# A change to a kernel

A Trainium2 kernel in raw Bass. Each change is traced through the code before it is run; then its result is given, and at the end why.

## The inputs

From the reference program:

~~~python
kernel_name = 'mk_decoder_preln_d2_seqx_r8_f08f6e'
~~~

The reference program's inputs, by name, type and shape:

~~~text
x: float32 [8, 128, 128]
ctx_768: float32 [8, 77, 96]
L0_attn_Wq: float32 [128, 1024]
L0_attn_Wkv: float32 [128, 2048]
L0_attn_Wo: float32 [1024, 128]
L0_attn_bo: float32 [128]
L0_attn_rel_emb: float32 [32, 16]
L0_xattn_Wq: float32 [128, 128]
L0_xattn_bq: float32 [128]
L0_xattn_Wk: float32 [96, 128]
L0_xattn_bk: float32 [128]
L0_xattn_Wv: float32 [96, 128]
L0_xattn_bv: float32 [128]
L0_xattn_Wo: float32 [128, 128]
L0_xattn_bo: float32 [128]
L0_ffn_gate_w: float32 [16, 128]
L0_ffn_expert_bias: float32 [16]
L0_ffn_w_gate: float32 [16, 128, 128]
L0_ffn_w_up: float32 [16, 128, 128]
L0_ffn_w_down: float32 [16, 128, 128]
L0_ffn_shared_gate_w: float32 [128, 128]
L0_ffn_shared_up_w: float32 [128, 128]
L0_ffn_shared_down_w: float32 [128, 128]
L1_attn_Wqkv: float32 [128, 384]
L1_attn_bqkv: float32 [384]
L1_attn_Wout: float32 [128, 128]
L1_attn_bout: float32 [128]
L1_attn_gamma: float32 [128]
L1_attn_beta: float32 [128]
L1_attn_W1: float32 [128, 512]
L1_attn_b1: float32 [512]
L1_attn_W2: float32 [512, 128]
L1_attn_b2: float32 [128]
L1_xattn_Wq: float32 [128, 128]
L1_xattn_bq: float32 [128]
L1_xattn_Wk: float32 [96, 128]
L1_xattn_bk: float32 [128]
L1_xattn_Wv: float32 [96, 128]
L1_xattn_bv: float32 [128]
L1_xattn_Wo: float32 [128, 128]
L1_xattn_bo: float32 [128]
L1_ffn_Wg: float32 [128, 8]
L1_ffn_W1: float32 [8, 128, 512]
L1_ffn_b1: float32 [8, 512]
L1_ffn_W2: float32 [8, 512, 128]
L1_ffn_b2: float32 [8, 128]
~~~

## The kernel

This version passes the check below. Parts that the changes do not touch are left out, as marked.

~~~python
from contextlib import ExitStack
import numpy as np
import concourse.bass as bass
from concourse import mybir
F32 = mybir.dt.float32
BF16 = mybir.dt.bfloat16
F32R = mybir.dt.float32r
ALU = mybir.AluOpType
ACT = mybir.ActivationFunctionType
AX = mybir.AxisListType.X
P = 128
B = 8
T = B * P
# ... lines 14 to 19 left out
CKV = 96
# ... lines 21 to 23 left out
FF = 512
# ... lines 25 to 62 left out
    earlier = (np.arange(P)[:, None] < np.arange(P)[None, :]).astype(np.float32)
# ... lines 64 to 79 left out
def keep_busy(pe, bank, tables, count):
    pick, ident_bf = tables[:2]
    for _ in range(count):
        pe.matmul(bank[:, 0:4 * P], ident_bf[0:CKV, :], pick[:, 0:4, :], start=True, stop=True)
def program(nc, a, out, scratch, spread0):
# ... lines 85 to 95 left out
    xn_all = sb("xn_all", [P, B, P])
    xnT_all = sb("xnT_all", [P, T])
    consts = sb("consts", [P, 2 * P + 2 * H + E1 + HG])
    ident = consts[:, 0:P]
# ... lines 100 to 114 left out
    earlier = sb("earlier", [P, P], BF16)
# ... lines 116 to 124 left out
    tables = (pick, ident_bf, earlier, ones, gate_w, ebias, wg, b2, x_done, routing)
# ... lines 126 to 130 left out
    stats_done, mv_done, rstd_done, normed, turn_done, copied = (
# ... lines 132 to 134 left out
    ln = {"stats_done": stats_done, "mv_done": mv_done, "rstd_done": rstd_done, "normed": normed, "turn_done": turn_done,
          "copied": copied, "ld_rest": ld_rest}
    HB = B // 2
# ... lines 138 to 150 left out
    def attention0():
        SC = float(DH0) ** -0.5
        GROUPS = 4 * B
        BLOCK = 4
        TURN, PV, DOWN, ADD, NORM = 2, 3, 4, 5, 6
        HT = HB * P
# ... lines 157 to 161 left out
        LATE = {GROUPS // 2 + NORM: range(0, HB)} | {GROUPS + NORM - 3 + b: range(HB + b, HB + b + 1) for b in range(HB)}
# ... lines 163 to 187 left out
        with ExitStack() as st:
# ... lines 189 to 214 left out
            sbk = ps("score", (P, 2, 512))
            tb = [ps(f"turn{j}", (P, HG, P)) for j in range(2)]
            pvf = ps("pv")
# ... lines 218 to 233 left out
            ln = {n: sem("n1_" + n) for n in ("made", "rstd", "xn")}
# ... lines 235 to 277 left out
            def _(pe):
# ... lines 279 to 297 left out
                def fill(k_):
                    what, j, of = fills[k_]
                    bank = fb[k_ % 2]
# ... lines 301 to 303 left out
                    else:
                        pe.wait_ge(copied, k_ + 1)
                    if what == "x":
                        for b in j:
                            pe.wait_ge(ln["xn"], b + 1)
# ... lines 309 to 317 left out
                    else:
                        half, hg = divmod(of, NG)
                        pe.wait_ge(copied, half + 1)
# ... lines 321 to 332 left out
                for n in range(len(fills_at)):
# ... lines 334 to 359 left out
                    if 0 <= g < GROUPS:
                        pe.wait_ge(S["normed"], g + 1)
# ... lines 362 to 387 left out
            def _(act):
# ... lines 389 to 398 left out
                act.activation(relT[:, :], p_rel, ACT.Copy).then_inc(S["rel_out"], 1)
# ... lines 400 to 407 left out
                def bias_out(hg):
                    act.wait_ge(S["ld_bias0" if hg == 0 else "ld_bias1"], 16 if hg == 0 else 16 * (NG - 1))
                    act.activation(free(bias0[:, HG * hg, :], [[P, 2], [2 * P, 2], [1, P]]),
                                   free(reversed0[:, HG * hg, P - 1:P], [[2 * P, 2], [P, 2], [-1, P]]),
                                   ACT.Copy).then_inc(S["bias_out"], 1)
                def fill_out(k_):
                    what, j, of = fills[k_]
                    bank = fb[k_ % 2]
# ... lines 416 to 418 left out
                    if what == "x":
                        width = P * len(j)
                        act.activation(xnT_all[:, P * j[0]:P * j[0] + width], bank[:, 0:width], ACT.Copy).then_inc(S["xT_out"], 1)
                    else:
                        if of >= 2:
                            act.wait_ge(S["scores_done"], BLOCK * (of - 1))
                        act.activation((q if what == "q" else k)[of % 2][:, j, :], bank[:, :], ACT.Copy).then_inc(S["qk_out"], 1)
# ... lines 426 to 430 left out
                for n in range(len(fills_at)):
# ... lines 432 to 443 left out
                    if 0 <= g < GROUPS:
# ... lines 445 to 447 left out
                        act.activation(pT[g % 2][:, :, :], tb[g % 2][:, :, :], ACT.Copy).then_inc(S["turned_out"], 1)
# ... lines 449 to 451 left out
            def _(dve):
# ... lines 453 to 455 left out
                for h in range(2):
# ... lines 457 to 464 left out
                    dve.tensor_scalar(var[:, half], mv[:, half, 1], LN_EPS, None, ALU.add).then_inc(mv_done, 1)
                for b in range(B):
                    dve.wait_ge(rstd_done, b // HB + 1)
                    dve.tensor_scalar(xn_all[:, b, :], x_all[:, b, :], mv[:, b, 0:1], rstd[:, b:b + 1],
                                      ALU.subtract, ALU.mult).then_inc(normed, 1)
# ... lines 470 to 485 left out
                for n in range(len(fills_at)):
                    if n < GROUPS:
# ... lines 488 to 495 left out
                        dve.scalar_tensor_tensor(out=pairs(s[n % 3]), in0=scores(), scalar=SC,
                                                 in1=bias0[:, HG * hg:HG * hg + HG, :].rearrange("p (r c) k -> p r (c k)", r=2),
                                                 op0=ALU.mult, op1=ALU.add).then_inc(S["biased"], 1)
# ... lines 499 to 505 left out
                    if 0 <= g < GROUPS:
# ... lines 507 to 509 left out
                        dve.tensor_tensor(p[g % 3][:, :, :], p[g % 3][:, :, :], free(ri[g % 3][:, :], [[1, HG], [0, P]]),
                                          ALU.mult).then_inc(S["normed"], 1)
# ... lines 512 to 520 left out
                    if 0 <= g < GROUPS and place(g)[2] == NG - 1:
# ... lines 522 to 525 left out
                        dve.tensor_tensor(x_all[:, b, :], yb[:, bb, :], x_all[:, b, :], ALU.add).then_inc(S["x_out"], 1)
                        dve.wait_ge(S["x_out"], b + 1)
                        dve.bn_stats(stats[:, b, :], x_all[:, b, :]).then_inc(ln["made"], 1)
                        dve.wait_ge(ln["made"], 3 * b + 1)
                        dve.bn_aggr(mv[:, b, :], stats[:, b, :]).then_inc(ln["made"], 1)
                        dve.wait_ge(ln["made"], 3 * b + 2)
                        dve.tensor_scalar(var[:, b:b + 1], mv[:, b, 1:2], LN_EPS, None, ALU.add).then_inc(ln["made"], 1)
                    g = n - NORM
                    if 0 <= g < GROUPS and place(g)[2] == NG - 1:
                        _, half, _, bb = place(g)
                        b = HB * half + bb
                        dve.wait_ge(ln["rstd"], b + 1)
                        dve.tensor_scalar(xn_all[:, b, :], x_all[:, b, :], mv[:, b, 0:1], rstd[:, b:b + 1],
                                          ALU.subtract, ALU.mult).then_inc(ln["xn"], 1)
            @block.gpsimd
            def _(pool):
# ... lines 542 to 548 left out
                pool.tensor_copy(ident_bf[:, :], ident).then_inc(S["made"], 1)
# ... lines 550 to 557 left out
                pool.wait_ge(normed, B)
                pool.tensor_tensor(x_all[:, :, :], x_all[:, :, :], free(bo_a0, [[0, B], [1, P]]),
                                   ALU.add).then_inc(S["with_bias"], 1)
                pool.tensor_copy(pick[:, :, :].rearrange("p e m -> p (e m)"), pick_f[:, :]).then_inc(S["made"], 1)
                def rstd_of(b):
                    pool.wait_ge(ln["made"], 3 * b + 3)
                    pool.tensor_tensor(rstd[:, b:b + 1], var[:, b:b + 1], eps_pow[:, b:b + 1],
                                       ALU.pow).then_inc(ln["rstd"], 1)
# ... lines 566 to 571 left out
                for b in range(B):
                    rstd_of(b)
    def cross_attention(l, buffers, banks, following, rows_at=None):
        SC = float(DH) ** -0.5
        STEPS = 2 * B
        SLOTS = B + 2
        EXP, TURN, PV = 1, 2, 3
        OUT, BACK, NORM, SLOT, ADD, STATS = PV + 1, PV + 2, PV + 3, PV + 4, PV + 5, PV + 6
# ... lines 580 to 586 stand in the diff
        back = bk[:, :].rearrange("p (h c) -> p h c", c=32)
        SPARE = HG * NKV
        names = ("q_done", "q_out", "scores_done", "scores_read", "max_done", "shifted", "exp_done", "turn_done",
                 "turned_out", "pv_done", "o_out", "back_done", "recip_done", "normed", "slot_done", "oT_out",
                 "y_done", "with_bias", "x_out", "stats_done", "aggr_done", "var_done", "rstd_done", "xn_done",
                 "xT_out", "pv_zeroed")
        if not xsem:
            xsem.update({n: gsem("x_" + n) for n in names})
        S = xsem
        one_layer = {"q_done": 2, "q_out": 2, "with_bias": 1, "pv_zeroed": 1, "slot_done": SLOTS}
        one_layer |= {n: STEPS for n in ("scores_done", "scores_read", "max_done", "shifted", "exp_done",
                                         "turn_done", "turned_out", "pv_done")}
        since = {n: l * one_layer.get(n, B) for n in names}
        bank_read = "scores_read" if l == 0 else "shifted"
        lent = {"y": sbk[0][:, 0, :], "score": [sbk[0][:, 1, :], sbk[1][:, 0, :], sbk[1][:, 1, :]],
                "turn": [tb[:, 0, :], tb[:, 1, :]], "pv": ob[:, :], "back": bk[:, :]}
# ... lines 603 to 606 left out
        def scores(n):
            return sbk[n % 2][:, :, 0:HG * NKV].rearrange("p u (h k) -> p u h k", h=HG)
        def tensor(pe):
            beside, rest = next_tensor(pe)
            def queries(j):
                if l == 0:
# ... lines 613 to 622 stand in the diff
            def scores_of(n):
# ... lines 624 to 634 stand in the diff
                    at = 32 * (2 * (n % 2) + u)
                    mm = pe.matmul(sbk[n % 2][:, u, 0:HG * NKV], q[at:at + 32, P * b:P * b + P],
                                   kblk[l][at:at + 32, b, :], start=True, stop=True)
                mm.then_inc(S["scores_done"], 1)
            def step(n):
                b = batch_at(n, ADD)
                if b is not None:
                    pe.wait_ge(S["oT_out"], since["oT_out"] + b + 1)
                    if n >= STEPS:
                        pe.wait_ge(S["shifted"], since["shifted"] + STEPS)
                    else:
                        pe.wait_ge(S[bank_read], since[bank_read] + n - 1)
                    if b >= 1:
# ... lines 648 to 655 stand in the diff
                k, odd = divmod(n - SLOT, 2)
                if not odd and 0 <= k < SLOTS:
                    if k < B:
                        pe.wait_ge(S["normed"], since["normed"] + k + 1)
                        mm = pe.transpose(bk[:, 0:P], o[k % 2][:, :], ident)
# ... lines 661 to 663 left out
                    if k >= 2:
                        pe.wait_ge(S["xn_done"], since["xn_done"] + k - 1)
                        mm = pe.transpose(bk[:, P:2 * P], xn_all[:, k - 2, :], ident)
                    mm.then_inc(S["slot_done"], 1)
                if n == TURN and l == 0:
                    keep_busy(pe, tb[:, 0, :], tables, 10)
                k = n - TURN
                if 0 <= k < STEPS:
# ... lines 672 to 674 left out
                    for u in range(2):
                        for j in range(HG):
                            mm = pe.transpose(tb[0:NKV, u, P * j:P * j + P], p[k % WEIGHTS][:, u, j, :], ident)
                    mm.then_inc(S["turn_done"], 1)
                k = n - PV
# ... lines 680 to 685 stand in the diff
                        hg = 2 * (k % 2) + u
                        for j in range(HG):
                            mm = pe.matmul(ob[32 * j:32 * j + VW, P * hg:P * hg + P], vx[l][:, b, HG * hg + j, :],
                                           pT[k % KEEP][:, u, P * j:P * j + P], start=True, stop=True)
                    mm.then_inc(S["pv_done"], 1)
                b = batch_at(n, BACK)
# ... lines 692 to 698 stand in the diff
                        pe.wait_ge(S["xT_out"], since["xT_out"] + b - 2)
                    for hg in range(4):
                        mm = pe.transpose(bk[:, P * hg:P * hg + P], oS[b % 2][:, P * hg:P * hg + P], ident)
                    mm.then_inc(S["back_done"], 1)
                if late:
                    scores_of(n)
                beside(n)
            return queries, step, rest
        def scalar(act):
# ... lines 708 to 716 stand in the diff
                if not odd and 0 <= k < SLOTS:
                    act.wait_ge(S["slot_done"], since["slot_done"] + k + 1)
                    if k < B:
                        if k >= 2:
                            act.wait_ge(S["y_done"], since["y_done"] + k - 1)
                        act.activation(oT[k % 2][:, :], bk[:, 0:P], ACT.Copy).then_inc(S["oT_out"], 1)
                    if k >= 2:
                        act.activation(xnT_all[:, P * (k - 2):P * (k - 1)], bk[:, P:2 * P],
                                       ACT.Copy).then_inc(S["xT_out"], 1)
                k = n - EXP
                if 0 <= k < STEPS:
# ... lines 728 to 733 left out
                if 0 <= k < STEPS:
# ... lines 735 to 737 left out
                    act.activation(pT[k % KEEP][:, :, :], tb[0:NKV, :, :], ACT.Copy).then_inc(S["turned_out"], 1)
                b = batch_at(n, OUT)
                if b is not None:
# ... lines 741 to 743 left out
                    act.activation(oS[b % 2][:, :], ob[:, :], ACT.Copy).then_inc(S["o_out"], 1)
                beside(n)
            return queries_out, step, rest
        def vector(dve):
            beside, rest = next_vector(dve)
            def zero():
                dve.memset(ob[:, :], 0.0).then_inc(S["pv_zeroed"], 1)
            def step(n):
# ... lines 752 to 762 left out
                if b is not None:
                    dve.wait_ge(S["y_done"], since["y_done"] + b + 1)
                    dve.wait_ge(S["with_bias"], since["with_bias"] + (1 if l == 0 else b // HB + 1))
                    dve.tensor_tensor(x_all[:, b, :], sbk[n % 2][:, 0, SPARE:SPARE + P], x_all[:, b, :],
                                      ALU.add).then_inc(S["x_out"], 1)
# ... lines 768 to 780 left out
                if b is not None:
# ... lines 782 to 784 left out
                    dve.tensor_scalar(var[:, b:b + 1], mv[:, b, 1:2], LN_EPS, None,
                                      ALU.add).then_inc(S["var_done"], 1)
                b = batch_at(n, NORM)
                if b is not None:
# ... lines 789 to 793 left out
                    dve.tensor_tensor(o[b % 2][:, :].rearrange("p (h d) -> p h d", d=DH), back[:, :, 0:DH],
                                      free(r[:, 0:1], [[1, H], [0, DH]]), ALU.mult).then_inc(S["normed"], 1)
                beside(n)
            return zero, step, rest
        def gpsimd(pool):
            early, rest = next_gpsimd(pool)
            def with_bias(first, count):
                part = x_all[:, first:first + count, :]
                pool.tensor_tensor(part, part, free(bo, [[0, count], [1, P]]), ALU.add).then_inc(S["with_bias"], 1)
            def step(n):
# ... lines 804 to 809 left out
                if b is not None:
# ... lines 811 to 814 left out
                    pool.tensor_scalar(xn_all[:, b, :], x_all[:, b, :], mv[:, b, 0:1], rstd[:, b:b + 1],
                                       ALU.subtract, ALU.mult).then_inc(S["xn_done"], 1)
            return early, with_bias, step, rest
        return (STEPS, STATS, END), next_sync, tensor, scalar, vector, gpsimd
    def chain(st):
        sb, ps, sem = tools(st, "x0_")
        home = sb("home", [P, B * KEYCOLS + 2 * T])
        late = sb("late", [P, 5 * T])
        sbk = [ps(f"score{j}", (P, 2, 512)) for j in range(2)]
        tb = ps("turn", (P, 2, 512))
        ob = ps("pv", (P, 4 * P))
# ... lines 826 to 832 left out
        def first_mixture(lent, x_at):
            sb, _, sem = tools(st, "e0_")
            return mixture0(sb, sem, lent, x_at, spread0, x_all, xnT_all, consts, tables, we_hi, we_lo, we_split, late,
                            second_attention)
        def second_attention(lent, m_at, m_parts):
# ... lines 838 to 843 left out
            def second_mixture(free_keys):
                def placed(lent, x_at):
                    sb, _, sem = tools(st, "m1_")
                    return mixture1(a, sb, sem, lent, x_at, m_at, m_parts, home, late, free_keys, x_all, xnT_all, consts,
# ... lines 848 to 850 left out
            return attention1(a, sb, sem, lent, m_at, home, late, kblk[0], vm, ln, x_all, xn_all, xnT_all,
                              consts, rows, cols, eps_pow, tables, second_cross)
        at_home = carve(home)
        (STEPS, STATS, END), sync, tensor, scalar, vector, gpsimd = cross_attention(
            0, buffers_in(at_home, at_home, at_home, at_home, sb), (sbk, tb, ob, bk), first_mixture)
# ... lines 856 to 905 left out
def split_weights(dve, comb, experts, parts, rest, split, before=0):
# ... lines 907 to 917 left out
def mixture0(sb, sem, banks, x_at, spread, x_all, xnT_all, consts, tables, w_hi, w_lo, w_split, late,
             following):
    ident = consts[:, 0:P]
    _, _, _, _, gate_w, ebias, _, _, _, routing = tables
    HALF = T // 2
    HB = B // 2
# ... lines 924 to 955 left out
    S = {n: sem(n) for n in names} | routing
# ... lines 957 to 983 left out
    def tensor(pe):
# ... lines 985 to 1016 left out
        def down(u):
            e, half = UNITS[u]
            pe.wait_ge(S["lo_done"], u + 1)
            if u == FIRST_OF[1]:
                pe.wait_ge(x_at["xT_out"], B)
            product(yb[half], e, 2, h_hi[u % 2][:, :], h_lo[u % 2][:, :], u == FIRST_OF[half],
                    u == LAST_OF[half]).then_inc(S["y_done"], 1)
# ... lines 1024 to 1066 left out
    def scalar(act):
        next_beside, next_rest = next_scalar(act)
        def x_high(half):
            act.wait_ge(x_at["xT_out"], HB * (half + 1))
            act.activation(x_hi[:, of_half(half)], xnT_all[:, of_half(half)], ACT.Copy).then_inc(S["x_hi_done"], 1)
# ... lines 1072 to 1090 left out
        def high_part(u):
# ... lines 1092 to 1094 left out
            act.activation(h_hi[u % 2][:, :], h[u % 2][:, :], ACT.Copy).then_inc(S["hi_done"], 1)
        def combine_out(half):
            act.wait_ge(S["wT_turned"], half + 1)
            act.activation(wT[:, of_half(half)], rbank[half][0:E0, :], ACT.Copy).then_inc(S["wT_ready"], 1)
        def y_out(half):
            act.wait_ge(S["y_done"], LAST_OF[half] + 1)
            act.activation(yT[half][:, :], yb[half], ACT.Copy).then_inc(S["yT_out"], 1)
# ... lines 1102 to 1144 left out
    def vector(dve):
# ... lines 1146 to 1200 left out
        def add_out(half):
            dve.wait_ge(S["turn_done"], half + 1)
            xp = x_all[:, HB * half:HB * half + HB, :]
            dve.tensor_tensor(xp, rb.rearrange("p (b d) -> p b d", d=P), xp, ALU.add).then_inc(S["added"], 1)
# ... lines 1205 to 1235 left out
def attention1(a, sb, sem, banks, m_at, home, late, old_keys, vm, ln, x_all, xn_all, xnT_all, consts, rows, cols,
               eps_pow, tables, following):
    bout, b2, gamma, beta = (rows[:, k, :] for k in (2, 3, 4, 5))
    ident = consts[:, 0:P]
# ... lines 1240 to 1242 left out
    NF = FF // P
    STEPS = 2 * B
    SPLIT = 512
    GROUPS = [[c for c in CLASSES if c[3] < SPLIT], [c for c in CLASSES if c[3] >= SPLIT]]
# ... lines 1247 to 1255 left out
    HB = B // 2
    HT = HB * P
    wqkv = sb("wqkv", [P, 3 * P])
    wout = sb("wout", [P, P])
    w1 = sb("w1", [P, FF])
    w2 = sb("w2", [P, NF, P])
# ... lines 1262 to 1273 left out
    lent = carve(late)
# ... lines 1275 to 1277 left out
    hT = lent("hT", [P, T])
    beta_b2 = sb("beta_b2", [P, P])
    rl = keys_or_relu[:, 0:NF * T].rearrange("p (f t) -> p f t", f=NF)
# ... lines 1281 to 1284 left out
    ld = ln["ld_rest"]
    def sync(sp):
        sp.dma_start(wqkv[:, :], a["L1_attn_Wqkv"]).then_inc(ld, 16)
        sp.dma_start(wout[:, :], a["L1_attn_Wout"]).then_inc(ld, 16)
        sp.dma_start(w1[:, :], a["L1_attn_W1"]).then_inc(ld, 16)
        sp.dma_start(w2[:, :, :], a["L1_attn_W2"].rearrange("(f p) d -> p f d", p=P)).then_inc(ld, 16)
        def rest():
            x_sync(sp)
        return rest
# ... lines 1294 to 1303 stand in the diff
             "shifted", "exp_done", "turn_done", "turned_out", "pv_done", "normed",
             "oT_done", "oT_out", "y_done", "step", "var_ready", "rstd_ready", "h_ready", "hT_done", "hT_out",
             "up_done", "relu_done", "down_done", "x_ready", "summed", "h_scaled", "xn_done", "xn_turned")
    S = {n: sem(n) for n in names}
    LOADS_SINCE = 16
    NORMS_SINCE = {"mv_done": B + 2, "rstd_done": 2, "normed": B, "turn_done": B, "copied": 2}
    TAIL = m_at["HALF_END"]
    UNITS = m_at["UNITS"]
# ... lines 1312 to 1321 stand in the diff
        return free(t, [[0, HB], [1, P]])
    def tensor(pe):
        x_queries, x_step, x_rest = x_tensor(pe)
        def rows_turned(h):
# ... lines 1326 to 1329 left out
            for b in range(HB * h, HB * h + HB):
                pe.wait_ge(*normed("normed", b + 1))
                mm = pe.transpose(turn_bank[h][:, P * (b % HB):P * (b % HB) + P], xn_all[:, b, :], ident)
            mm.then_inc(ln["turn_done"], HB)
        def queries_and_keys(h):
            pe.wait_ge(*normed("copied", h + 1))
# ... lines 1336 to 1338 left out
            for j in (1, 0):
                pe.matmul(qk_bank[2 * h + j][:, :], wqkv[:, P * j:P * j + P], xnT_all[:, HT * h:HT * h + HT],
                          start=True, stop=True).then_inc(S["qk_done"], 1)
        def values(b):
# ... lines 1343 to 1347 left out
            for h0, nh, at, n_rows in VALUES:
                lhs = xnT_all[:, P * b:P * b + P] if at is None else xk[:, b, at:at + n_rows]
# ... lines 1350 to 1377 left out
        def outputs(n):
            b, g = divmod(n, 2)
            pe.wait_ge(S["turned_out"], n + 1)
            if g == 0:
                pe.wait_ge(S["v_out"], b + 1)
                if b >= 2:
                    pe.wait_ge(S["normed"], b - 1)
                elif b == 1:
# ... lines 1386 to 1390 left out
        def out_turned(h):
            for b in range(HB * h, HB * h + HB):
                pe.wait_ge(S["normed"], b + 1)
                mm = pe.transpose(o_bank[h][:, P * (b % HB):P * (b % HB) + P], o[:, b, :], ident)
# ... lines 1395 to 1401 left out
        def h_turned(h):
            pe.wait_ge(S["h_ready"], h + 1)
            pe.wait_ge(S["oT_out"], h + 1)
            for b in range(HB * h, HB * h + HB):
                mm = pe.transpose(o_bank[h][:, P * (b % HB):P * (b % HB) + P], hh[:, b, :], ident)
            mm.then_inc(S["hT_done"], 1)
        def up(h):
# ... lines 1409 to 1453 stand in the diff
                scores(n)
            if 1 <= n <= STEPS:
                weights_turned(n - 1)
            if n >= 2:
                outputs(n - 2)
        def beside(u):
            if u == TURN_AT:
# ... lines 1461 to 1465 left out
        def rest(last_turned):
            for n in range(EARLY, STEPS + 2):
# ... lines 1468 to 1480 left out
                if n == STEPS:
                    pe.wait_ge(S["shifted"], STEPS)
                    pe.wait_ge(S["v_out"], B)
                    up(0)
            finish()
        return beside, rest
    def scalar(act):
        x_queries_out, x_step, x_rest = x_scalar(act)
# ... lines 1489 to 1494 left out
        def weights_out(n):
# ... lines 1496 to 1498 left out
            if n % 2 == 0:
                act.activation(pT[0][:, :, :], tb[0][:, :, :], ACT.Copy).then_inc(S["turned_out"], 1)
            else:
                act.activation(pT[1][:, 0, :], tb[1][:, 0, :], ACT.Copy)
                act.activation(pT[1][0:80, 1, :], tb[1][0:80, 1, :], ACT.Copy).then_inc(S["turned_out"], 1)
        def out_out(h):
            act.wait_ge(S["oT_done"], h + 1)
            act.activation(oT[:, HT * h:HT * h + HT], o_bank[h][:, :], ACT.Identity,
                           bias=cols[:, 8:9]).then_inc(S["oT_out"], 1)
        def h_out(h):
            act.wait_ge(S["hT_done"], h + 1)
            act.activation(hT[:, HT * h:HT * h + HT], o_bank[h][:, :], ACT.Identity, scale=cols[:, 13:14],
                           bias=cols[:, 14:15]).then_inc(S["hT_out"], 1)
# ... lines 1512 to 1518 stand in the diff
            act.activation(xnT_all[:, HT * h:HT * h + HT], turn_bank[h][:, :], ACT.Copy).then_inc(ln["copied"], 1)
        def queries_and_keys_out(h):
            for k, j in enumerate((1, 0)):
# ... lines 1522 to 1530 stand in the diff
            if u == PROJECT_AT:
                queries_and_keys_out(0)
            if u == UNITS - 1:
                act.preload_act_table(ACT.Exp)
        def rest(last_out):
            for n in range(STEPS + 1):
                if n < STEPS:
# ... lines 1538 to 1545 left out
                    queries_and_keys_out(1)
                if n == OT0:
                    out_out(0)
                if n == HT0:
# ... lines 1550 to 1563 stand in the diff
        x_early, x_with_bias, x_step, x_rest = x_gpsimd(pool)
        def block_keys(b):
            pool.wait_ge(S["qk_out"], 2 * (b // HB) + 1)
            for h0, nh, stride, col in CLASSES:
# ... lines 1568 to 1571 left out
                                   ALU.mult).then_inc(S["kb_done"], 1)
        def rstd_of(k, h):
            at = slice(HB * h, HB * h + HB)
            pool.wait_ge(S["var_ready"], k)
# ... lines 1576 to 1586 stand in the diff
            for b in range(HB):
                ins = pool.tensor_scalar(hh[:, b, :], y[:, b, :], mv[:, b, 0:1], rstd[:, b:b + 1], ALU.subtract, ALU.mult)
# ... lines 1589 to 1602 stand in the diff
        def row_rstd(h):
            at = slice(HB * h, HB * h + HB)
            pool.wait_ge(*normed("mv_done", h + 1))
            pool.tensor_tensor(rstd[:, at], var[:, at], eps_pow[:, at], ALU.pow).then_inc(ln["rstd_done"], 1)
# ... lines 1607 to 1609 left out
        def with_bias(h):
            pool.wait_ge(*normed("turn_done", HB * (h + 1)))
            pool.tensor_tensor(halves(xn_all)[h], halves(xn_all)[h], row(bout), ALU.add).then_inc(S["x_ready"], 1)
        def rest():
# ... lines 1614 to 1621 left out
            for h in range(2):
                pool.tensor_tensor(halves(x_all)[h], halves(x_all)[h], row(beta), ALU.add).then_inc(S["x_ready"], 1)
            pool.tensor_tensor(beta_b2[:, :], beta, b2, ALU.add).then_inc(S["x_ready"], 1)
            second_half_of_stage()
        return beside, rest
    def vector(dve):
        steps = [0]
        x_zero, x_step, x_rest = x_vector(dve)
# ... lines 1630 to 1634 left out
        def shift(n):
            b, g = divmod(n, 2)
            bank = sbk[n % 2]
# ... lines 1638 to 1644 left out
            for h0, nh, keys, c0 in parts:
                steps[0] += 1
                dve.wait_ge(S["step"], steps[0])
                ins = dve.tensor_tensor(free(s[n % 4][:, c0:c0 + nh * keys], [[keys, nh], [1, keys]]),
                                        free(bank[:, c0:c0 + nh * keys], [[keys, nh], [1, keys]]),
# ... lines 1650 to 1652 left out
        def values_out(b):
            dve.wait_ge(S["scores_done"], 2 * b + 2)
            for n_rows, h0, h1 in ((P, 0, 10), (80, 10, 16)):
                src = sbk[1][0:n_rows, V_AT + DH * h0:V_AT + DH * h1].rearrange("p (h d) -> p h d", d=DH)
# ... lines 1657 to 1659 left out
        def normalised(b):
            dve.wait_ge(S["pv_done"], 2 * b + 2)
            own_values(dve.reciprocal(r[:, b % 2, :], ob[b % 2][:, :, DH]))
            dve.tensor_tensor(o[:, b, :].rearrange("p (h d) -> p h d", d=DH), ob[b % 2][:, :, 0:DH],
                              free(r[:, b % 2, :], [[1, H], [0, DH]]), ALU.mult).then_inc(S["normed"], 1)
        def statistics(t, h):
# ... lines 1666 to 1668 left out
            dve.tensor_scalar(var[:, HB * h:HB * h + HB], mv[:, HB * h:HB * h + HB, 1], LN_EPS, None,
                              ALU.add).then_inc(S["var_ready"], 1)
        ys = halves(y)
        def with_y(h):
            dve.wait_ge(S["y_done"], h + 1)
# ... lines 1674 to 1717 stand in the diff
            own_values(*[dve.bn_stats(st6[:, b, :], x_all[:, b, :]) for b in range(first, first + count)])
        def row_variance(h):
            own_values(*[dve.bn_aggr(mv[:, b, :], st6[:, b, :]) for b in range(HB * h, HB * h + HB)])
            dve.tensor_scalar(var[:, HB * h:HB * h + HB], mv[:, HB * h:HB * h + HB, 1], LN_EPS, None,
                              ALU.add).then_inc(ln["mv_done"], 1)
        def row_norm(b):
            dve.wait_ge(*normed("rstd_done", b // HB + 1))
            dve.tensor_scalar(xn_all[:, b, :], x_all[:, b, :], mv[:, b, 0:1], rstd[:, b:b + 1],
                              ALU.subtract, ALU.mult).then_inc(ln["normed"], 1)
        def repeated(h, of):
            dve.wait_ge(*normed("copied", h + 1))
            for reps, stride, keys, at in of:
                dve.tensor_copy(free(xk[:, HB * h, at:at + 1], [[XK, HB], [keys, reps], [1, keys]]),
                                free(xnT_all[:, HT * h:HT * h + 1], [[P, HB], [0, reps], [stride, keys]])).then_inc(
# ... lines 1732 to 1774 left out
def mixture1(a, sb, sem, banks, x_at, m_at, m_parts, home, late, free_keys, x_all, xnT_all, consts, tables, we_hi, we_lo):
    ident = consts[:, 0:P]
    rank = consts[:, 2 * P + 2 * H:2 * P + 2 * H + E1]
    pick, ident_bf, earlier, ones, _, _, wg, b2, x_done, routing = tables
    NF = FF // P
# ... lines 1780 to 1784 left out
    w1 = [raw[j][0] for j in range(2)]
    w2 = [raw[j][1].rearrange("p (f d) -> p f d", f=NF) for j in range(2)]
# ... lines 1787 to 1815 left out
    S = {n: sem(n) for n in names} | routing
# ... lines 1817 to 1833 left out
    def split_expert(pool, e, j, lot, first=False):
        pool.wait_ge(landed[j], 32 * (lot + 1))
        if not first:
            pool.wait_ge(S["h_done"], NF * (2 * (e - 1) + 1 - j))
# ... lines 1838 to 1847 left out
    turned = cb[0][0:CKV, :].bitcast(BF16)
    def sync(sp):
        loads(sp)
        sp.wait_ge(S["y_done"], 1)
        with sp.Fori(1, E1 // 2, 1) as i:
            for j in range(2):
                sp.wait_ge(S["w2_split"], 2 * (2 * i + j - 1))
                load(sp, j, 2 * i + j)
                sp.wait_ge(S["gelu_done"], NF * (4 * i + j - 1))
                load_bias(sp, j, 2 * i + j)
    def tensor(pe):
# ... lines 1859 to 1868 left out
        def hidden(u, f, j, half, first=False):
            part = slice(HALF * half, HALF * half + HALF)
            if not first or u >= 1:
                pe.wait_ge(S["gelu_done"], NF * (u - 1) + f + 1)
# ... lines 1873 to 1889 left out
        def output(u, k, j, expert_splits, first=False, halfway=None):
# ... lines 1891 to 1893 left out
            for f in range(NF):
                if f == NF // 2 and halfway is not None:
                    halfway()
                pe.wait_ge(S["lo_done"], NF * u + f + 1)
# ... lines 1898 to 1900 left out
        def beside(n):
            if n == 16:
                pe.wait_ge(x_at["shifted"], 4 * B)
                pe.transpose(b2_turned, b2[:, :], ident[0:E1, 0:E1]).then_inc(S["b2_done"], 1)
# ... lines 1905 to 1927 left out
        def rest():
# ... lines 1929 to 1934 left out
            pe.wait_ge(S["gelu_done"], 3 * NF + 1)
# ... lines 1936 to 1961 left out
    def scalar(act):
        def x_high(half):
            part = slice(HALF * half, HALF * half + HALF)
            act.wait_ge(x_at["xT_out"], B + 4 * half + 4)
            act.activation(x_hi[:, part], xnT_all[:, part], ACT.Copy).then_inc(S["x_hi_done"], 1)
        def gelu(u, k, j, f):
            act.wait_ge(S["h_done"], NF * u + f + 1)
            act.activation(h[k % 2][f], hb[f], ACT.Gelu, bias=b1[j][:, f:f + 1]).then_inc(S["gelu_done"], 1)
        def high(u, k, f):
            act.wait_ge(S["gelu_done"], NF * u + f + 1)
            act.activation(h_hi[k % 2][f], h[k % 2][f], ACT.Copy).then_inc(S["hi_done"], 1)
        def buffers_free(u, first=False):
            if not first or u >= 2:
                act.wait_ge(S["lo_done"], NF * (u - 1))
# ... lines 1976 to 1984 left out
        def weight(u, k, first=False):
# ... lines 1986 to 1988 left out
            act.activation(cs[k % 2][:, :], cb[k % 2], ACT.Copy).then_inc(S["c_out"], 1)
# ... lines 1990 to 2180 left out
~~~

## The check

Each version is built for the chip and then run in the instruction-level simulator with its race detector on. The run must end, and the outputs must be finite and agree with the reference within bounds. A version can fail by a data race, a semaphore race, a deadlock, NaN or inf, wrong values, a read of memory that it has not written, or a refusal by the build. The simulator fills memory that was never written with NaN and refuses most reads of bytes that still belong to an earlier tile.

## Change 1, to the kernel above

~~~diff
--- before.py
+++ after.py
@@ -580,7 +580,7 @@
         WEIGHTS = TURN - EXP + 1
         KEEP = PV - TURN + 1
         END = 2 * SLOTS + SLOT
-        LATE = 6
+        TURN_AT, LATE = 6, 7
         bo = (bo_x0, bo_x1)[l]
         q, s, p, pT, oS, m, r, o, oT = buffers
         sbk, tb, ob, bk = banks
@@ -613,10 +613,8 @@
                     bank = sbk[j][:, 0, :]
                 else:
                     pe.wait_ge(*rows_at["turned"](j))
-                    bank = sbk[0][:, j, :]
-                    if j == 0:
-                        pe.wait_ge(*rows_at["up_read"])
-                    else:
+                    bank = (sbk[0], sbk[LATE % 2])[j][:, 0, :]
+                    if j == 1:
                         pe.wait_ge(S[bank_read], since[bank_read] + LATE - 1)
                 pe.matmul(bank, wqx[l][:, :], xnT_all[:, 512 * j:512 * j + 512], start=True,
                           stop=True).then_inc(S["q_done"], 1)
@@ -624,11 +622,10 @@
                 b = n // 2
                 if n == 0:
                     pe.wait_ge(S["q_out"], since["q_out"] + (2 if l == 0 else 1))
-                    pe.wait_ge(S["pv_zeroed"], since["pv_zeroed"] + 1)
                 if n >= 2:
                     pe.wait_ge(S[bank_read], since[bank_read] + n - 1)
-                if l == 1 and n == 1:
-                    pe.wait_ge(*rows_at["down_read"])
+                if l == 1 and n == TURN_AT:
+                    pe.wait_ge(*rows_at["turned"](1))
                 if l == 1 and n == LATE:
                     pe.wait_ge(S["q_out"], since["q_out"] + 2)
                 for u in range(2):
@@ -648,8 +645,11 @@
                         pe.wait_ge(S["x_out"], since["x_out"] + b)
                     pe.matmul(sbk[n % 2][:, 0, SPARE:SPARE + P], oT[b % 2][:, :], wox[l][:, :], start=True,
                               stop=True).then_inc(S["y_done"], 1)
-                late = l == 1 and n == LATE
-                if late:
+                late = l == 1 and n in (TURN_AT, LATE)
+                if l == 1 and n == TURN_AT:
+                    pe.wait_ge(S[bank_read], since[bank_read] + n - 1)
+                    rows_at["turn"](pe, sbk[n % 2][:, 0, :])
+                elif late:
                     queries(1)
                 elif n < STEPS:
                     scores_of(n)
@@ -680,6 +680,8 @@
                 if 0 <= k < STEPS:
                     b = k // 2
                     pe.wait_ge(S["turned_out"], since["turned_out"] + k + 1)
+                    if k == 0:
+                        pe.wait_ge(S["pv_zeroed"], since["pv_zeroed"] + 1)
                     if k % 2 == 0 and b >= 1:
                         pe.wait_ge(S["o_out"], since["o_out"] + b)
                     for u in range(2):
@@ -692,7 +694,7 @@
                 if b is not None:
                     pe.wait_ge(S["o_out"], since["o_out"] + b + 1)
                     if b == 0 and l == 1:
-                        pe.wait_ge(*rows_at["turned"](1))
+                        pe.wait_ge(*rows_at["down_read"])
                     if b >= 1:
                         pe.wait_ge(S["oT_out"], since["oT_out"] + b)
                     if b >= 3:
@@ -708,9 +710,12 @@
             beside, rest = next_scalar(act)
             def queries_out(j):
                 act.wait_ge(S["q_done"], since["q_done"] + j + 1)
-                act.activation(q[:, 512 * j:512 * j + 512], sbk[j][:, 0, :] if l == 0 else sbk[0][:, j, :], ACT.Identity,
+                act.activation(q[:, 512 * j:512 * j + 512], (sbk[j] if l == 0 else (sbk[0], sbk[LATE % 2])[j])[:, 0, :],
+                               ACT.Identity,
                                bias=cols[:, 3 * l:3 * l + 1]).then_inc(S["q_out"], 1)
             def step(n):
+                if l == 1 and n == TURN_AT:
+                    rows_at["turn_out"](act, sbk[n % 2][:, 0, :])
                 if l == 1 and n == LATE:
                     queries_out(1)
                 k, odd = divmod(n - SLOT, 2)
@@ -1294,10 +1299,10 @@
     sbk, spare, pv = banks["score"], banks["spare"], banks["pv"]
     tb = [k.rearrange("p (j t) -> p j t", t=P) for k in banks["turn"]]
     ob = [k[:, 0:H * (DH + 1)].rearrange("p (h d) -> p h d", h=H) for k in pv]
-    ob_rows = [k[:, :].rearrange("p (b d) -> p b d", b=HB) for k in pv]
+    down_rows = [k[:, :].rearrange("p (b d) -> p b d", b=HB) for k in (pv[0], spare[0])]
     tb_rows = [k.rearrange("p j t -> p (j t)") for k in tb]
     o_bank, y_bank = [spare[0], tb_rows[0]], [spare[1], tb_rows[1]]
-    up_bank = [spare[1], spare[0], sbk[0], sbk[1]]
+    up_bank = [[spare[1], spare[0], sbk[0], sbk[1]], [spare[0], pv[0], spare[0], pv[0]]]
     turn_bank = [pv[0], spare[0]]
     qk_bank = [pv[0], spare[1], spare[0], spare[1]]
     names = ("xk0_ready", "xk1_ready", "qk_done", "qk_out", "v_out", "kb_done", "scores_done",
@@ -1312,10 +1317,17 @@
     ROOT_AT, NORM_AT, TURN_AT, PROJECT_AT, REPEAT_AT = TAIL + 5, TAIL + 5, TAIL + 8, TAIL + 10, UNITS - 2
     def normed(name, count):
         return ln[name], NORMS_SINCE[name] + count
-    rows_at = {"turned": lambda h: normed("copied", 2 + h + 1), "up_read": (S["relu_done"], 2 * NF),
-               "down_read": (S["summed"], 4)}
+    def next_turned(pe, bank, h):
+        for b in range(HB * h, HB * h + HB):
+            pe.wait_ge(S["xn_done"], b + 1)
+            mm = pe.transpose(bank[:, P * (b % HB):P * (b % HB) + P], xn_all[:, b, :], ident)
+        mm.then_inc(S["xn_turned"], 1)
+    def next_out(act, bank, h):
+        act.wait_ge(S["xn_turned"], h + 1)
+        act.activation(xnT_all[:, HT * h:HT * h + HT], bank, ACT.Copy).then_inc(ln["copied"], 1)
+    rows_at = {"turned": lambda h: normed("copied", 2 + h + 1), "down_read": (S["summed"], 4),
+               "turn": lambda pe, bank: next_turned(pe, bank, 1), "turn_out": lambda act, bank: next_out(act, bank, 1)}
     (X_STEPS, X_STATS, X_END), x_sync, x_tensor, x_scalar, x_vector, x_gpsimd = following(rows_at, xk)
-    HALF1_AT = 3
     def halves(ap):
         return [ap[:, HB * h:HB * h + HB, :] for h in range(2)]
     def row(t):
@@ -1409,45 +1421,39 @@
             pe.wait_ge(S["hT_out"], h + 1)
             if h == 0:
                 pe.wait_ge(S["summed"], 1)
+            if h == 1:
+                pe.wait_ge(S["relu_done"], NF)
+                pe.wait_ge(S["summed"], 2)
             for f in range(NF):
-                if h == 1:
-                    pe.wait_ge(S["relu_done"], f + 1)
-                pe.matmul(up_bank[f][:, :], w1[:, P * f:P * f + P], hT[:, HT * h:HT * h + HT],
+                if h == 1 and f >= 2:
+                    pe.wait_ge(S["relu_done"], NF + f - 1)
+                pe.matmul(up_bank[h][f][:, :], w1[:, P * f:P * f + P], hT[:, HT * h:HT * h + HT],
                           start=True, stop=True).then_inc(S["up_done"], 1)
         def down(h):
+            if h == 0:
+                pe.wait_ge(S["normed"], B - 1)
+            else:
+                pe.wait_ge(S["relu_done"], 2 * NF)
             for b in range(HB * h, HB * h + HB):
                 for f in range(NF):
                     pe.wait_ge(S["relu_done"], NF * h + f + 1)
-                    mm = pe.matmul(ob_rows[h][:, b % HB, :], rl[:, f, P * b:P * b + P], w2[:, f, :],
+                    mm = pe.matmul(down_rows[h][:, b % HB, :], rl[:, f, P * b:P * b + P], w2[:, f, :],
                                    start=(f == 0), stop=(f == NF - 1))
             mm.then_inc(S["down_done"], 1)
-        def next_turned(h):
-            bank = (tb_rows[1], spare[0])[h]
-            if h == 0:
-                pe.wait_ge(S["summed"], 2)
-            else:
-                pe.wait_ge(S["relu_done"], 2 * NF)
-            for b in range(HB * h, HB * h + HB):
-                pe.wait_ge(S["xn_done"], b + 1)
-                mm = pe.transpose(bank[:, P * (b % HB):P * (b % HB) + P], xn_all[:, b, :], ident)
-            mm.then_inc(S["xn_turned"], 1)
         def finish():
+            down(0)
             out_turned(1)
             projected(1)
-            down(0)
+            next_turned(pe, sbk[1], 0)
+            x_queries(0)
             h_turned(1)
+            x_step(0)
+            x_step(1)
             up(1)
+            x_step(2)
             down(1)
-            next_turned(0)
-            keep_busy(pe, tb_rows[0], tables, 3)
-            x_queries(0)
-            keep_busy(pe, tb_rows[0], tables, 3)
-            for n in range(X_END):
+            for n in range(3, X_END):
                 x_step(n)
-                if n in (0, 1):
-                    keep_busy(pe, tb_rows[0], tables, 4)
-                if n == HALF1_AT:
-                    next_turned(1)
             x_rest()
         def step(n):
             if n < STEPS:
@@ -1512,7 +1518,7 @@
         def relu(h):
             for f in range(NF):
                 act.wait_ge(S["up_done"], NF * h + f + 1)
-                act.activation(rl[:, f, HT * h:HT * h + HT], up_bank[f][:, :], ACT.Relu,
+                act.activation(rl[:, f, HT * h:HT * h + HT], up_bank[h][f][:, :], ACT.Relu,
                                bias=cols[:, 9 + f:10 + f]).then_inc(S["relu_done"], 1)
         def rows_out(h):
             act.wait_ge(*normed("turn_done", HB * (h + 1)))
@@ -1522,9 +1528,6 @@
                 act.wait_ge(S["qk_done"], 2 * h + k + 1)
                 act.activation((q, kk)[j][:, HT * h:HT * h + HT], qk_bank[2 * h + j][:, :], ACT.Identity,
                                bias=cols[:, 6 + j:7 + j]).then_inc(S["qk_out"], 1)
-        def next_out(h):
-            act.wait_ge(S["xn_turned"], h + 1)
-            act.activation(xnT_all[:, HT * h:HT * h + HT], (tb_rows[1], spare[0])[h], ACT.Copy).then_inc(ln["copied"], 1)
         def beside(u):
             if u == TURN_AT:
                 rows_out(0)
@@ -1550,14 +1553,14 @@
                     h_out(0)
             relu(0)
             out_out(1)
+            next_out(act, sbk[1][:, :], 0)
+            x_queries_out(0)
             h_out(1)
+            x_step(0)
+            x_step(1)
             relu(1)
-            next_out(0)
-            x_queries_out(0)
-            for n in range(X_END):
+            for n in range(2, X_END):
                 x_step(n)
-                if n == HALF1_AT:
-                    next_out(1)
             x_rest()
         return beside, rest
     def gpsimd(pool):
@@ -1576,11 +1579,14 @@
             pool.tensor_tensor(rstd[:, at], var[:, at], eps_pow[:, at], ALU.pow).then_inc(S["rstd_ready"], 1)
         def h_scaled(h):
             ns, hs = halves(xn_all)[h], halves(hh)[h]
-            pool.wait_ge(S["summed"], h + 1)
+            pool.wait_ge(S["summed"], 2 * h + 1)
             pool.wait_ge(S["h_ready"], h + 1)
             pool.tensor_tensor(ns, hs, row(gamma), ALU.mult).then_inc(S["x_ready"], 1)
             pool.wait_ge(S["x_ready"], h + 6)
             pool.tensor_tensor(ns, ns, row(beta_b2[:, :]), ALU.add).then_inc(S["h_scaled"], 1)
+        def next_with_bias(h):
+            pool.wait_ge(S["xn_done"], HB * (h + 1))
+            x_with_bias(HB * h, HB)
         def second_half_of_stage():
             rstd_of(1, 0)
             pool.wait_ge(S["rstd_ready"], 1)
@@ -1589,14 +1595,15 @@
             ins.then_inc(S["h_ready"], 1)
             h_scaled(0)
             x_early(0)
-            rstd_of(2, 1)
+            rstd_of(2, 0)
+            rstd_of(3, 0)
+            rstd_of(4, 1)
+            next_with_bias(0)
             h_scaled(1)
-            for k, h in ((3, 0), (4, 0), (5, 1), (6, 1)):
-                rstd_of(k, h)
-                if k in (4, 6):
-                    pool.wait_ge(S["xn_done"], HB * (h + 1))
-                    x_with_bias(HB * h, HB)
             x_early(1)
+            rstd_of(5, 1)
+            rstd_of(6, 1)
+            next_with_bias(1)
             for n in range(2 * B + X_STATS):
                 x_step(n)
             x_rest()
@@ -1674,44 +1681,50 @@
             dve.wait_ge(S["x_ready"], h + 1)
             dve.tensor_tensor(ys[h], y_bank[h][:, :].rearrange("p (b d) -> p b d", d=P), halves(xn_all)[h],
                               ALU.add).then_inc(S["summed"], 1)
-            dve.wait_ge(S["summed"], h + 1)
+            dve.wait_ge(S["summed"], 2 * h + 1)
             statistics(y, h)
         def with_down(h):
             dve.wait_ge(S["down_done"], h + 1)
             dve.wait_ge(S["h_scaled"], h + 1)
-            dve.tensor_tensor(ys[h], ob_rows[h], halves(xn_all)[h], ALU.add).then_inc(S["summed"], 1)
-            dve.wait_ge(S["summed"], h + 3)
+            dve.tensor_tensor(ys[h], down_rows[h], halves(xn_all)[h], ALU.add).then_inc(S["summed"], 1)
+            dve.wait_ge(S["summed"], 2 * h + 2)
             statistics(y, h)
             own_values(*[dve.scalar_tensor_tensor(out=y[:, b, :], in0=y[:, b, :], scalar=mv[:, b, 0:1], in1=gamma,
                                                   op0=ALU.subtract, op1=ALU.mult) for b in range(HB * h, HB * h + HB)])
         def next_rows(h):
-            dve.wait_ge(S["rstd_ready"], 2 * h + 3)
+            dve.wait_ge(S["rstd_ready"], 3 * h + 2)
             dve.wait_ge(S["x_ready"], 4)
             own_values(*[dve.scalar_tensor_tensor(out=x_all[:, b, :], in0=y[:, b, :], scalar=rstd[:, b:b + 1],
                                                   in1=x_all[:, b, :], op0=ALU.mult, op1=ALU.add)
                          for b in range(HB * h, HB * h + HB)])
             statistics(x_all, h)
         def next_norm(h):
-            dve.wait_ge(S["rstd_ready"], 2 * h + 4)
+            dve.wait_ge(S["rstd_ready"], 3 * h + 3)
             for b in range(HB * h, HB * h + HB):
                 dve.tensor_scalar(xn_all[:, b, :], x_all[:, b, :], mv[:, b, 0:1], rstd[:, b:b + 1],
                                   ALU.subtract, ALU.mult).then_inc(S["xn_done"], 1)
-        def finish():
-            with_y(1)
-            dve.wait_ge(S["rstd_ready"], 2)
-            for b in range(HB, B):
+        def h_normed(h):
+            dve.wait_ge(S["rstd_ready"], 3 * h + 1)
+            for b in range(HB * h, HB * h + HB):
                 ins = dve.tensor_scalar(hh[:, b, :], y[:, b, :], mv[:, b, 0:1], rstd[:, b:b + 1], ALU.subtract, ALU.mult)
             ins.then_inc(S["h_ready"], 1)
+        def finish():
             with_down(0)
             next_rows(0)
+            with_y(1)
             next_norm(0)
+            h_normed(1)
+            x_step(0)
+            x_step(1)
+            x_step(2)
+            dve.wait_ge(S["relu_done"], 2 * NF)
             x_zero()
             with_down(1)
-            x_step(0)
+            x_step(3)
             next_rows(1)
-            x_step(1)
+            x_step(4)
             next_norm(1)
-            for n in range(2, 2 * B + X_STATS):
+            for n in range(5, 2 * B + X_STATS):
                 x_step(n)
             x_rest()
         def row_statistics(first, count):
~~~

### Trace

1. Hunks in order.
 - `TURN_AT, LATE = 6, 7`: two late steps instead of one.
 - `queries(j)` for l=1: banks `sbk[0][:,0]` and `sbk[1][:,0]`; the `up_read` wait goes.
 - `scores_of`: the `pv_zeroed` wait moves to the first PV; the n=1 `down_read` wait becomes a `turned(1)` wait at n=6.
 - `step` on the tensor queue: a row transpose at n=6, queries at n=7. BACK b=0 now waits on `down_read`.
 - `queries_out` and scalar `step`: matching banks, with `turn_out` at n=6.
 - attention1: `down_rows`, a two-row `up_bank`, and `next_turned`/`next_out` made bank-parametric.
 - `up`, `down` and `finish` on tensor, scalar, gpsimd and vector: reordered; thresholds on `summed`, `rstd_ready` and `var_ready` renumbered; `keep_busy` calls dropped.

2. Counts on the vector queue. The sequence is with_y(0), with_down(0), next_rows(0), with_y(1), with_down(1), next_rows(1).
 `summed` runs 1, 2, 3, 4 over with_y(0), with_down(0), with_y(1), with_down(1). The waits are `2 * h + 1` (1, 3) and `2 * h + 2` (2, 4), and `down_read` is 4. All agree.
 `var_ready` runs 1 to 6 in that sequence. Pool issues rstd (1,0), (2,0), (3,0), (4,1), (5,1), (6,1). next_rows waits 2 and 5, next_norm 3 and 6, h_normed(1) 4. Each value names the right half.

3. Can pool and vector block each other? Pool after rstd 4 runs `next_with_bias(0)`, which waits xn_done 4. Vector's next_norm(0) needs only rstd 3, so it proceeds. `h_scaled(1)` waits summed 3 and h_ready 2; h_normed(1) needs rstd 4, already issued. with_down(1) needs h_scaled 2, and rstd 5 needs var_ready 5 from with_down(1). No cycle appears. x_ready is 5 after the beta work, so `h + 6` gives 6 and 7, as before.

4. Overwrites there. h_scaled(1) writes `xn_all` half 1, which with_y(1) reads: summed 3 closes it. rstd(3,0) overwrites what next_rows(0) reads, and var_ready 3 is raised after that read. with_down(1) rewrites `y` and `mv` half 1 read by h_normed(1): h_scaled 2 stands behind h_ready 2.

5. PSUM in attention1. down(0) writes `pv[0]`, whose last attention reader is normalised(6), which raises normed to 7; the wait is `B - 1` = 7. next_turned into `sbk[1]` comes after down(0), which waited relu_done 4, so up(0)'s bank f=3 has been read. up(1) uses spare[0], pv[0], spare[0], pv[0]: relu_done 4 frees spare[0], summed 2 frees pv[0], and f=2, 3 wait relu_done 5 and 6. down(1) into spare[0] waits relu_done 8. Each reuse waits for its reader, as the Trainium skill's PSUM page requires by bank.

6. Cross-attention bank mapping is left out. The printed waits (bk with spare[0], ob with pv[0]) are consistent with score banks spare[1], pv[1] and the two sbk. Is the loss of `up_read` and of `down_read` at n=1 covered? queries(0) waits copied 3, which follows relu(0) on the scalar queue; down(0) had already waited relu_done 4. pv[1] is no longer used by down; out_turned(1) waits normed 8 before any cross score. Turn banks: with_y(1) reads turn[1] before next_norm(0), and next_turned waits on xn_done. h_out(1) reads turn[0], and up(1) waits hT_out 2 before x_step(2) transposes into it.

7. ob: `x_zero` comes after vector's wait for relu_done 8, so relu f=3 has read pv[0]. The first PV at n=3 waits pv_zeroed. For l=0 the same wait now sits at PV, ahead of the first matmul into ob. bk: BACK b=0 waits summed 4, after with_down(1) has read spare[0].

8. Queue order through steps 0 to 3. Tensor: queries(0), h_turned(1), steps 0 and 1, up(1), step 2, down(1), step 3. Scalar: queries_out(0), h_out(1), steps 0 and 1, relu(1), step 2. Vector: h_normed(1), steps 0 to 2, relu wait, zero, with_down(1), step 3. Step 2's scores wait shifted 1 and its transpose needs exp 0, done in scalar step 1. up(1) at f=2 needs relu 5, which stands behind scalar steps 0 and 1; those need only the shifted value from vector step 0. The chain advances.

9. n=6. The tensor queue waits shifted 5, so score 4 has left bank 0, then xn_done 8. Vector's next_norm(1) stands after x_step(4), which supplies shifted 5 and needs scores from steps up to 4. Scalar step 6 starts with `turn_out`. The late scores_of(6) waits copied 4, from that scalar copy, so bank 0 is not overwritten early.

10. n=7. queries(1) goes to bank 1 after shifted 6, so score 5 is read; `LATE % 2` = 1 matches in queries_out. scores_of(7) is at the step's end, behind SLOT k=0 (7-7=0), which waits normed 1. Does that normed need scores 7? `batch_at` is left out. If batch b falls at offset + 2b, as SLOT does, NORM b=0 is in vector step 6 and needs only score 6, issued at the end of step 6. If it falls at offset + 2b + 1, NORM is in vector step 7, probably behind scores 7 (some score lines are left out), and the queues would lock. The constants OUT 4, BACK 5, NORM 6, SLOT 7, ADD 8 form one chain with SLOT's even rule, and PV of k=1 falls exactly at n=4. The printed evidence favours the even reading, though it does not prove it.

11. With that reading, BACK b=1 at n=7 waits oT_out 1. Scalar step 7 runs queries_out(1) first, whose matmul is already issued, then the SLOT copy. Tensor reaches scores_of(7) with q_out 2 met. Vector step 7 then proceeds.

12. Early writes in SBUF. queries_out(0) now writes `q`, and steps 0 to 2 write score buffers, while up(1) and down(1) still read hT and rl. The carving of these buffers is left out, so aliasing cannot be tested here. `xnT_all` half 0 is rewritten by next_out(0) after attention's values and queries. `x_early(1)` also moves ahead of rstd 5; its body is unseen, and nothing printed makes down(1) depend on it.

13. Operands and names. Transposes and matmuls read SBUF and write PSUM; relu and the adds read PSUM from scalar and vector; pool touches SBUF only. `next_turned` and `next_out` use names already bound. The removed `ob_rows` and `HALF1_AT` have no remaining printed use.

14. Weighing. No printed line yields a certain fault. The residual risks are a lock at n=7 if `batch_at` is odd, and an alias of a cross buffer with rl or hT. The riskiest new access is the n=6 transpose into score bank 0, closed by the shifted wait before it and the `turned(1)` wait after it. The forecast is a pass.

Verdict before the run: it passes the check (chance of passing: 66 in 100).

### Result

The version passed the check.

## Why change 1 passed

A near version failed with a data race:

~~~text
PsumBankConflict: PSUM bank conflict (core 0): PE WRITE(x0_score0) and the earlier Activation READ(x0_score0) both use PSUM bank 0, partitions 0-31, and nothing orders them: the earlier instruction is Activation instruction #422 and engine PE is only synchronized with Activation instructions through #421.
Prior Instruction I-5181 : ACT Activation wait:S[a1_xn_turned]>=2 out=[dt.float32@xnT_all_set+512:[[1024, 128], [1, 512]]] in=[dt.float32@x0_score0_set:[[1024, 128], [1, 512]], 0, 1, 0] func=ActivationFunctionType.Copy  update:S[ln_copied]++1
[cut]
~~~

From that version to this one:

~~~diff
--- before.py
+++ after.py
@@ -625,5 +625,7 @@
                 if n >= 2:
                     pe.wait_ge(S[bank_read], since[bank_read] + n - 1)
-                if l == 1 and n == STEPS // 2:
+                if l == 1 and n == TURN_AT:
+                    pe.wait_ge(*rows_at["turned"](1))
+                if l == 1 and n == LATE:
                     pe.wait_ge(S["q_out"], since["q_out"] + 2)
                 for u in range(2):
~~~

The place most easily broken is tensor step 6 of the second cross-attention. `rows_at["turn"](pe, sbk[n % 2][:, 0, :])` puts the turned rows into `sbk[0][:, 0, :]`, ScalarE copies that bank out in `turn_out`, and `scores_of(6)`, run at the end of the same step, writes the same bank. Its ordinary wait, `shifted` at 5 above the base, only shows that score 4 has been read; it says nothing of the copy. The added `pe.wait_ge(*rows_at["turned"](1))` at `n == TURN_AT` does. It stands for `ln["copied"]` at 2 + 4 = 6, which the copy itself raises.

The near version lacked that line. Its message names the copy: Activation #422, `wait:S[a1_xn_turned]>=2`, reading `x0_score0` into `xnT_all` from column 512, with PE synchronized only through #421. The cut message does not print the PE instruction; it is likely the first matmul of `scores_of(6)`.

The hunk also moves the `q_out` wait from `STEPS // 2` = 8 to `LATE` = 7, where `scores_of(7)` reuses the bank that `queries_out(1)` reads. Whether that alone would fail is not run.

The rule is in the message and in the Trainium skill's PSUM page: two engines on one bank and quadrant need an order. The page says the hardware raises an error rather than stalling.

The trace in hindsight. The forecast was right, and for the right cause. Step 9 decided it: it put the n=6 transpose between the `shifted` wait and the `turned(1)` wait, and step 14 named the same access as the riskiest. The near run confirms that choice. Recounted as counts above each semaphore's base, step 9 holds.

Step 10 rested on the left-out `batch_at` and guessed the even reading; the pass shows that no lock at n=7 occurs, without printing the function. Step 12 left aliasing of the score buffers with `rl` and `hT` open, and step 6 left the bank mapping open; the simulator reported no fault from either. None of this settles the chip.

To carry over. When a step lends a score bank to another producer and then writes its own scores there, check that those writes and the borrower's read-out are ordered, as here by the writer's wait on the borrower's read-out semaphore, since the wait for the previous scores does not cover that copy.
